# A change to a kernel

A Trainium2 kernel in raw Bass. Each change is traced through the code before it is run; then its result is given, and at the end why.

## The inputs

The reference program's inputs, by name, type and shape:

~~~text
x: float32 [32, 64, 1024]
cond_128: float32 [32, 128]
L0_cond_W0: float32 [128, 128]
L0_cond_b0: float32 [128]
L0_cond_W1: float32 [128, 128]
L0_cond_b1: float32 [128]
L0_cond_W2: float32 [128, 8]
L0_cond_b2: float32 [8]
L0_cond_weight: float32 [8, 64, 64, 1]
L0_cond_bias_k: float32 [8, 64]
L0_ffn_W_base: float32 [1024, 1024]
L0_ffn_gate_W: float32 [8, 1024]
L0_ffn_A: float32 [8, 8, 1024]
L0_ffn_B: float32 [8, 1024, 8]
~~~

## The kernel

This version passes the check below.

~~~python
import concourse.bass as bass
from concourse import mybir
from contextlib import ExitStack
F32 = mybir.dt.float32
F32R = mybir.dt.float32r
U32 = mybir.dt.uint32
I32 = mybir.dt.int32
ACT = mybir.ActivationFunctionType
ALU = mybir.AluOpType
AX = mybir.AxisListType
P = 128
BATCH, CH, D = 32, 64, 1024
TOK = BATCH * CH
TILES = TOK // P
PAIRS = TILES // 2
KC = D // P
K = 8
E, R = 8, 8
ER = E * R
SCALING = 2.0
HID = 128
GZ = E + ER
OG = P // K
NG = CH // OG
G = 3
WIDTH = [364, 366, 366]
FIRST = [0, 364, 730]
NCOL = GZ + D
assert sum(WIDTH) == NCOL
SKIP = [GZ, 0, 0]
OUT0 = [0, WIDTH[0] - GZ, WIDTH[0] - GZ + WIDTH[1]]
OUTN = [WIDTH[0] - GZ, WIDTH[1], WIDTH[2]]
C_EMB, C_W0, C_W1, C_W2 = 0, 32, 160, 288
C_B0, C_B1, C_B2 = 296, 297, 298
C_MLP = 306
C_BK = 306
C_WL = C_BK + P
C_ALL = C_WL + NG * P
PC = 2
PIECES = G * KC // PC
PER_G = KC // PC
def build(nc, x, xt, wext, bt, small, out):
    x_t = x.rearrange("b c h -> (b c) h").rearrange("(t p) h -> t p h", p=P)
    out_t = out.rearrange("b c h -> (b c) h").rearrange("(t p) h -> t p h", p=P)
    with ExitStack() as ctx:
        def sb(name, shape, dt=F32):
            return ctx.enter_context(nc.sbuf_tensor(name, shape, dt))
        def ps(name):
            return ctx.enter_context(nc.psum_tensor(name, [P, 512], F32))
        def sem(name):
            return ctx.enter_context(nc.semaphore(name))
        w_raw = sb("w_raw", [P, KC * NCOL])
        w_hi = sb("w_hi", [P, KC * NCOL], F32R)
        w_lo = sb("w_lo", [P, KC * NCOL], F32R)
        fold = sb("fold", [P, PC * max(WIDTH)])
        w_part = sb("w_part", [P, NCOL])
        part_hi = sb("part_hi", [P, NCOL], F32R)
        part_lo = sb("part_lo", [P, NCOL], F32R)
        w_sum = sb("w_sum", [P, NCOL])
        b_hi = sb("b_hi", [P, D], F32R)
        b_lo = sb("b_lo", [P, D], F32R)
        xt_raw = sb("xt_raw", [P, 2, D])
        xt_hi = sb("xt_hi", [P, 2, D], F32R)
        xt_lo = sb("xt_lo", [P, 2, D], F32R)
        x_nat = sb("x_nat", [P, 2, D])
        z_hi = sb("z_hi", [P, NCOL], F32R)
        z_lo = sb("z_lo", [P, NCOL], F32R)
        out_sb = sb("out_sb", [P, 2, D])
        agg = sb("agg", [P, TILES, CH])
        blk_hi = sb("blk_hi", [P, 2, P], F32R)
        blk_lo = sb("blk_lo", [P, 2, P], F32R)
        bias = sb("bias", [P, TILES])
        par = sb("par", [P, C_ALL])
        act_g = sb("act_g", [P, 2, BATCH])
        ones = sb("ones", [1, BATCH])
        ones_r = sb("ones_r", [P, P], F32R)
        att_max = sb("att_max", [BATCH, 1])
        att_exp = sb("att_exp", [BATCH, K])
        att_sum = sb("att_sum", [BATCH, 1])
        att_inv = sb("att_inv", [BATCH, 1])
        att_rep = sb("att_rep", [BATCH, OG, K])
        att_t = sb("att_t", [P, BATCH])
        att_diag = sb("att_diag", [P, OG, BATCH])
        ident32 = sb("ident32", [BATCH, BATCH])
        group_mask = sb("group_mask", [P, OG])
        ident = sb("ident", [P, P])
        ident_r = sb("ident_r", [P, P], F32R)
        expert_i = sb("expert_i", [P, E], I32)
        expert_no = sb("expert_no", [P, E])
        logits = sb("logits", [P, E])
        z_a = sb("z_a", [P, ER])
        top = sb("top", [P, 8])
        top_at = sb("top_at", [P, 8], U32)
        onehot = sb("onehot", [P, 2, E])
        ratio = sb("ratio", [P, 1])
        denom = sb("denom", [P, 1])
        weight = sb("weight", [P, 2])
        gate_a = sb("gate_a", [P, E])
        gate = sb("gate", [P, E])
        lora = sb("lora", [P, ER])
        lora_split = sb("lora_split", [P, 2, ER], F32R)
        lora_t = sb("lora_t", [P, P], F32R)
        z_ps = [ps(f"z_ps{g}") for g in range(G)]
        o_ps = [ps(f"o_ps{g}") for g in range(G)]
        t_ps = ps("t_ps")
        s_ps = ps("s_ps")
        mlp_loaded = sem("mlp_loaded")
        par_loaded = sem("par_loaded")
        bt_loaded = sem("bt_loaded")
        xt_loaded = [sem("xt_loaded_even"), sem("xt_loaded_odd")]
        xn_loaded = [sem("xn_loaded_even"), sem("xn_loaded_odd")]
        w_loaded = [sem(f"w_loaded{n}") for n in range(PIECES)]
        out_stored = [sem("out_stored_even"), sem("out_stored_odd")]
        consts = sem("consts")
        zeros_ready = sem("zeros_ready")
        expert_ready = sem("expert_ready")
        ident_ready = sem("ident_ready")
        mlp_mm = sem("mlp_mm")
        mlp_g = sem("mlp_g")
        att_step = sem("att_step")
        att_exped = sem("att_exped")
        att_mm = sem("att_mm")
        diag_ready = sem("diag_ready")
        bias_mm = sem("bias_mm")
        bias_ready = sem("bias_ready")
        agg_mm = sem("agg_mm")
        agg_ready = sem("agg_ready")
        w0_hi_ready = sem("w0_hi_ready")
        w_hi_ready = sem("w_hi_ready")
        w_lo_ready = sem("w_lo_ready")
        fold_step = sem("fold_step")
        part_hi_ready = sem("part_hi_ready")
        part_lo_ready = sem("part_lo_ready")
        sum_mm = sem("sum_mm")
        sum_ready = sem("sum_ready")
        b_hi_ready = sem("b_hi_ready")
        b_lo_ready = sem("b_lo_ready")
        x_hi_ready = sem("x_hi_ready")
        x_lo_ready = sem("x_lo_ready")
        x0_hi_ready = sem("x0_hi_ready")
        x01_lo_ready = sem("x01_lo_ready")
        x_biased = sem("x_biased")
        z_done = sem("z_done")
        z_hi_ready = sem("z_hi_ready")
        z_lo_ready = sem("z_lo_ready")
        blk_hi_ready = sem("blk_hi_ready")
        blk_lo_ready = sem("blk_lo_ready")
        o_done = sem("o_done")
        gate_step = sem("gate_step")
        ratio_ready = sem("ratio_ready")
        lora_t_mm = sem("lora_t_mm")
        lora_t_ready = sem("lora_t_ready")
        main_done = sem("main_done")
        evacuated = sem("evacuated")
        GATE_STEPS = 13
        def w_cols(w, g, k):
            at = KC * FIRST[g] + k * WIDTH[g]
            return w[:, at:at + WIDTH[g]]
        def piece(w, n):
            g, q = n // PER_G, n % PER_G
            at = KC * FIRST[g] + q * PC * WIDTH[g]
            return w[:, at:at + PC * WIDTH[g]]
        def z_cols(z, g):
            return z[:, FIRST[g]:FIRST[g] + WIDTH[g]]
        block = ctx.enter_context(nc.Block())
        @block.sync
        def _(sp):
            def load_xt(t, parity):
                sp.dma_start(xt_raw[:, parity, :], xt[t]).then_inc(xt_loaded[parity], 16)
            def load_xn(t, parity):
                sp.dma_start(x_nat[:, parity, :], x_t[t]).then_inc(xn_loaded[parity], 16)
            sp.dma_start(par[:, 0:C_MLP], small[:, 0:C_MLP]).then_inc(mlp_loaded, 16)
            load_xt(0, 0)
            for n in range(PIECES):
                sp.dma_start(piece(w_raw, n), piece(wext, n)).then_inc(w_loaded[n], 16)
                if n == PER_G - 1:
                    sp.dma_start(par[:, C_MLP:C_ALL], small[:, C_MLP:C_ALL]).then_inc(par_loaded, 16)
                if n == 2 * PER_G - 1:
                    load_xt(1, 1)
            for half in range(2):
                sp.dma_start(out_sb[half * ER:(half + 1) * ER, 0, :], bt).then_inc(bt_loaded, 16)
            load_xn(0, 0)
            load_xn(1, 1)
            def step(j, parity, load=True, early=False):
                t = 2 * j + parity
                if load:
                    if early:
                        sp.wait_ge(x01_lo_ready, 2 * t)
                    else:
                        sp.wait_ge(x_lo_ready, t - 2)
                    load_xt(t + 1, 1 - parity)
                sp.wait_ge(evacuated, G * t)
                sp.dma_start(out_t[t - 1], out_sb[:, 1 - parity, :]).then_inc(out_stored[1 - parity], 16)
                if load:
                    load_xn(t + 1, 1 - parity)
            step(0, 1, early=True)
            step(1, 0, early=True)
            step(1, 1)
            with sp.Fori(2, PAIRS - 1) as j:
                step(j, 0)
                step(j, 1)
            step(PAIRS - 1, 0)
            step(PAIRS - 1, 1, load=False)
            for g in range(G):
                sp.wait_ge(evacuated, G * (TILES - 1) + g + 1)
                cols = slice(OUT0[g], OUT0[g] + OUTN[g])
                sp.dma_start(out_t[TILES - 1][:, cols], out_sb[:, 1, cols]).then_inc(out_stored[1], 16)
            sp.wait_ge(out_stored[0], PAIRS * 16)
            sp.wait_ge(out_stored[1], (PAIRS - 1 + G) * 16)
        @block.gpsimd
        def _(pool):
            nc.gpsimd.memset(ones[:, :], 1.0).then_inc(consts, 1)
            nc.gpsimd.memset(ones_r[:, :].bitcast(F32), 1.0).then_inc(zeros_ready, 1)
            nc.gpsimd.memset(ident32[:, :], 0.0).then_inc(consts, 1)
            nc.gpsimd.memset(group_mask[:, :], 1.0).then_inc(consts, 1)
            nc.gpsimd.memset(ident[:, :], 0.0).then_inc(consts, 1)
            nc.gpsimd.memset(blk_hi[:, :, :].bitcast(U32), 0).then_inc(zeros_ready, 1)
            nc.gpsimd.memset(blk_lo[:, :, :].bitcast(U32), 0).then_inc(zeros_ready, 1)
            pool.wait_ge(consts, 4)
            nc.gpsimd.affine_select(out=ident32[:, :], in_=ident32[:, :], compare_op=ALU.not_equal, fill=1.0,
                                    base=0, pattern=[[-1, BATCH]], channel_multiplier=1).then_inc(consts, 1)
            nc.gpsimd.affine_select(out=group_mask[:, :], in_=group_mask[:, :], compare_op=ALU.is_ge, fill=0.0,
                                    base=0, pattern=[[-K, OG]], channel_multiplier=1).then_inc(consts, 1)
            pool.wait_ge(consts, 6)
            nc.gpsimd.affine_select(out=group_mask[:, :], in_=group_mask[:, :], compare_op=ALU.is_ge, fill=0.0,
                                    base=K - 1, pattern=[[K, OG]], channel_multiplier=-1).then_inc(consts, 1)
            nc.gpsimd.affine_select(out=ident[:, :], in_=ident[:, :], compare_op=ALU.not_equal, fill=1.0,
                                    base=0, pattern=[[-1, P]], channel_multiplier=1).then_inc(consts, 1)
            nc.gpsimd.iota(expert_i[:, :], pattern=[[1, E]], base=0, channel_multiplier=0).then_inc(consts, 1)
            pool.wait_ge(consts, 9)
            nc.gpsimd.tensor_copy(expert_no[:, :], expert_i[:, :]).then_inc(expert_ready, 1)
            def x_low(t, parity):
                pool.wait_ge(x_hi_ready, t)
                nc.gpsimd.tensor_tensor(xt_lo[:, parity, :], xt_raw[:, parity, :],
                                        xt_hi[:, parity, :].bitcast(F32), ALU.subtract).then_inc(x_lo_ready, 1)
            def fold_group(g):
                width = PC * WIDTH[g]
                n0 = PER_G * g
                pool.wait_ge(w_loaded[n0], 16)
                for q in range(1, PER_G):
                    pool.wait_ge(w_loaded[n0 + q], 16)
                    if q > 1:
                        pool.wait_ge(fold_step, n0 + q - 1)
                    nc.gpsimd.tensor_tensor(fold[:, 0:width], piece(w_raw, n0) if q == 1 else fold[:, 0:width],
                                            piece(w_raw, n0 + q), ALU.add).then_inc(fold_step, 1)
                pool.wait_ge(fold_step, n0 + PER_G - 1)
                nc.gpsimd.tensor_tensor(z_cols(w_part, g), fold[:, 0:WIDTH[g]], fold[:, WIDTH[g]:width],
                                        ALU.add).then_inc(fold_step, 1)
                pool.wait_ge(part_hi_ready, g + 1)
                nc.gpsimd.tensor_tensor(z_cols(part_lo, g), z_cols(w_part, g), z_cols(part_hi, g).bitcast(F32),
                                        ALU.subtract).then_inc(part_lo_ready, 1)
            def step(j, parity):
                t = 2 * j + parity
                x_low(t + 1, 1 - parity)
            for g in range(G):
                fold_group(g)
            step(0, 1)
            with pool.Fori(1, PAIRS - 1) as j:
                step(j, 0)
                step(j, 1)
            step(PAIRS - 1, 0)
        @block.scalar
        def _(act):
            def x_high(j, parity, first=False):
                t = 2 * j + parity
                act.wait_ge(xt_loaded[parity], (j + 1) * 16)
                if not first:
                    act.wait_ge(z_done, G * (t - 1))
                nc.scalar.activation(xt_hi[:, parity, :], xt_raw[:, parity, :], ACT.Copy).then_inc(x_hi_ready, 1)
            def w_high(n):
                act.wait_ge(w_loaded[n], 16)
                nc.scalar.activation(piece(w_hi, n), piece(w_raw, n), ACT.Copy).then_inc(w_hi_ready, 1)
            def z_high(t, g, first=False):
                act.wait_ge(z_done, G * t + g + 1)
                if not first:
                    act.wait_ge(o_done, G * (t - 1) + g + 1)
                nc.scalar.activation(z_cols(z_hi, g), z_ps[g][:, 0:WIDTH[g]], ACT.Copy).then_inc(z_hi_ready, 1)
            def block_high(t, parity, first=False):
                if not first:
                    act.wait_ge(o_done, G * (t - 1))
                for s in range(2):
                    rows = slice(CH * s, CH * (s + 1))
                    nc.scalar.activation(blk_hi[rows, parity, rows],
                                         agg[rows, bass.ds(t, 1), :].rearrange("p t c -> p (t c)"),
                                         ACT.Copy).then_inc(blk_hi_ready, 1)
            def part_high(g):
                act.wait_ge(fold_step, PER_G * (g + 1))
                nc.scalar.activation(z_cols(part_hi, g), z_cols(w_part, g), ACT.Copy).then_inc(part_hi_ready, 1)
            def sum_copy(g):
                act.wait_ge(sum_mm, g + 1)
                nc.scalar.activation(z_cols(w_sum, g), s_ps[:, 0:WIDTH[g]], ACT.Copy).then_inc(sum_ready, 1)
            def step(j, parity, last=False):
                t = 2 * j + parity
                z_high(t - 1, 2)
                act.wait_ge(lora_t_mm, t)
                nc.scalar.activation(lora_t[:, :], t_ps[:, 0:P], ACT.Copy).then_inc(lora_t_ready, 1)
                if not last:
                    x_high(j + parity, 1 - parity)
                z_high(t, 0)
                block_high(t, parity)
                if last:
                    ratio_exp(t)
                    z_high(t, 1)
                else:
                    z_high(t, 1)
                    ratio_exp(t)
            def ratio_exp(t):
                act.wait_ge(gate_step, GATE_STEPS * t + 3)
                nc.scalar.activation(ratio[:, 0:1], top[:, 0:1], ACT.Exp, bias=top[:, 1:2],
                                     scale=-1.0).then_inc(ratio_ready, 1)
            nc.scalar.preload_act_table(ACT.Gelu)
            act.wait_ge(mlp_loaded, 16)
            for layer, at in ((0, C_B0), (1, C_B1)):
                act.wait_ge(mlp_mm, layer + 1)
                nc.scalar.activation(act_g[:, layer, :], s_ps[:, BATCH * layer:BATCH * (layer + 1)], ACT.Gelu,
                                     bias=par[:, at:at + 1]).then_inc(mlp_g, 1)
            nc.scalar.preload_act_table(ACT.Exp)
            w_high(1)
            act.wait_ge(att_step, 1)
            nc.scalar.activation(att_exp[:, :], s_ps[0:BATCH, 64:64 + K], ACT.Exp, bias=att_max[:, 0:1],
                                 accum_out=att_sum[:, 0:1]).then_inc(att_exped, 1)
            w_high(2)
            w_high(3)
            w_high(4)
            w_high(5)
            z_high(0, 0, first=True)
            part_high(0)
            for g in range(NG):
                act.wait_ge(agg_mm, g + 1)
                src = (o_ps + [t_ps])[g][0:CH, :].rearrange("p (o t s) -> p t o s", o=OG, s=2)[:, :, :, 0]
                nc.scalar.activation(agg[0:CH, :, OG * g:OG * (g + 1)], src, ACT.Copy).then_inc(agg_ready, 1)
                if g < PER_G - 2:
                    w_high(PER_G + g + 2)
            act.wait_ge(zeros_ready, 3)
            act.wait_ge(agg_ready, 2 * NG)
            block_high(0, 0, first=True)
            sum_copy(0)
            for n in range(2 * PER_G, PIECES):
                w_high(n)
                if n == 2 * PER_G + 1:
                    z_high(0, 1, first=True)
            x_high(0, 1, first=True)
            part_high(1)
            act.wait_ge(consts, 8)
            nc.scalar.activation(ident_r[:, :], ident[:, :], ACT.Copy).then_inc(ident_ready, 1)
            ratio_exp(0)
            act.wait_ge(bt_loaded, 32)
            nc.scalar.activation(b_hi[:, :], out_sb[:, 0, :], ACT.Copy).then_inc(b_hi_ready, 1)
            z_high(0, 2, first=True)
            act.wait_ge(lora_t_mm, 1)
            nc.scalar.activation(lora_t[:, :], t_ps[:, 0:P], ACT.Copy).then_inc(lora_t_ready, 1)
            sum_copy(1)
            x_high(1, 0)
            part_high(2)
            block_high(1, 1, first=True)
            z_high(1, 0)
            sum_copy(2)
            z_high(1, 1)
            ratio_exp(1)
            with act.Fori(1, PAIRS - 1) as j:
                step(j, 0)
                step(j, 1)
            step(PAIRS - 1, 0)
            step(PAIRS - 1, 1, last=True)
            act.wait_ge(lora_t_mm, TILES)
            nc.scalar.activation(lora_t[:, :], t_ps[:, 0:P], ACT.Copy).then_inc(lora_t_ready, 1)
            z_high(TILES - 1, 2)
        @block.vector
        def _(dve):
            def x_low(t, half):
                cols = slice(half * D // 2, (half + 1) * D // 2)
                nc.vector.tensor_tensor(xt_lo[:, t, cols], xt_raw[:, t, cols],
                                        xt_hi[:, t, cols].bitcast(F32), ALU.subtract).then_inc(x01_lo_ready, 1)
            def w_low(n):
                dve.wait_ge(w0_hi_ready if n == 0 else w_hi_ready, max(n, 1))
                nc.vector.tensor_tensor(piece(w_lo, n), piece(w_raw, n), piece(w_hi, n).bitcast(F32),
                                        ALU.subtract).then_inc(w_lo_ready, 1)
            def z_low(t, g):
                dve.wait_ge(z_hi_ready, G * t + g + 1)
                nc.vector.tensor_tensor(z_cols(z_lo, g), z_ps[g][:, 0:WIDTH[g]], z_cols(z_hi, g).bitcast(F32),
                                        ALU.subtract).then_inc(z_lo_ready, 1)
            def block_low(t, parity):
                dve.wait_ge(blk_hi_ready, 2 * t + 2)
                for s in range(2):
                    rows = slice(CH * s, CH * (s + 1))
                    nc.vector.tensor_tensor(blk_lo[rows, parity, rows],
                                            agg[rows, bass.ds(t, 1), :].rearrange("p t c -> p (t c)"),
                                            blk_hi[rows, parity, rows].bitcast(F32),
                                            ALU.subtract).then_inc(blk_lo_ready, 1)
            def x_bias(j, parity, cols=slice(0, D)):
                t = 2 * j + parity
                dve.wait_ge(xn_loaded[parity], (j + 1) * 16)
                nc.vector.scalar_tensor_tensor(x_nat[:, parity, cols], w_sum[:, GZ + cols.start:GZ + cols.stop],
                                               bias[:, bass.ds(t, 1)], x_nat[:, parity, cols],
                                               ALU.mult, ALU.add).then_inc(x_biased, 1)
            def gating(t, first=False):
                base = GATE_STEPS * t
                dve.wait_ge(o_done, G * t + 1)
                nc.vector.scalar_tensor_tensor(logits[:, :], w_sum[:, 0:E], bias[:, bass.ds(t, 1)],
                                               o_ps[0][:, 0:E], ALU.mult, ALU.add).then_inc(gate_step, 1)
                dve.wait_ge(gate_step, base + 1)
                nc.vector.scalar_tensor_tensor(z_a[:, :], w_sum[:, E:GZ], bias[:, bass.ds(t, 1)],
                                               o_ps[0][:, E:GZ], ALU.mult, ALU.add).then_inc(gate_step, 1)
                nc.vector.max(top[:, :], logits[:, :]).then_inc(gate_step, 1)
                dve.wait_ge(ratio_ready, t + 1)
                nc.vector.tensor_scalar(denom[:, :], ratio[:, :], 1.0, 1.0 / SCALING,
                                        ALU.add, ALU.mult).then_inc(gate_step, 1)
                nc.vector.max_index(top_at[:, :], top[:, :], logits[:, :]).then_inc(gate_step, 1)
                dve.wait_ge(gate_step, base + 4)
                nc.vector.reciprocal(weight[:, 0:1], denom[:, :]).then_inc(gate_step, 1)
                dve.wait_ge(gate_step, base + 5)
                nc.vector.tensor_tensor(onehot[:, :, :], expert_no[:, None, :].to_broadcast([P, 2, E]),
                                        top_at[:, 0:2, None].to_broadcast([P, 2, E]),
                                        ALU.is_equal).then_inc(gate_step, 1)
                dve.wait_ge(gate_step, base + 6)
                nc.vector.tensor_tensor(weight[:, 1:2], weight[:, 0:1], ratio[:, :],
                                        ALU.mult).then_inc(gate_step, 1)
                dve.wait_ge(gate_step, base + 7)
                nc.vector.tensor_scalar(gate_a[:, :], onehot[:, 0, :], weight[:, 0:1], None,
                                        ALU.mult).then_inc(gate_step, 1)
                dve.wait_ge(gate_step, base + 9)
                nc.vector.scalar_tensor_tensor(gate[:, :], onehot[:, 1, :], weight[:, 1:2], gate_a[:, :],
                                               ALU.mult, ALU.add).then_inc(gate_step, 1)
                dve.wait_ge(gate_step, base + 10)
                nc.vector.tensor_tensor(lora[:, :].rearrange("p (e r) -> p e r", r=R),
                                        z_a[:, :].rearrange("p (e r) -> p e r", r=R),
                                        gate[:, :, None].to_broadcast([P, E, R]),
                                        ALU.mult).then_inc(gate_step, 1)
                dve.wait_ge(gate_step, base + 11)
                nc.vector.tensor_copy(lora_split[:, 0, :], lora[:, :]).then_inc(gate_step, 1)
                dve.wait_ge(gate_step, base + 12)
                nc.vector.tensor_tensor(lora_split[:, 1, :], lora[:, :], lora_split[:, 0, :].bitcast(F32),
                                        ALU.subtract).then_inc(gate_step, 1)
            def add_out(j, parity, first=False, groups=range(G)):
                t = 2 * j + parity
                dve.wait_ge(x_biased, t + G)
                if not first:
                    dve.wait_ge(out_stored[parity], j * 16)
                for g in groups:
                    cols = slice(OUT0[g], OUT0[g] + OUTN[g])
                    dve.wait_ge(main_done, G * t + g + 1)
                    nc.vector.tensor_tensor(out_sb[:, parity, cols], o_ps[g][:, SKIP[g]:SKIP[g] + OUTN[g]],
                                            x_nat[:, parity, cols], ALU.add).then_inc(evacuated, 1)
            def step(j, parity, early=False, last=False):
                t = 2 * j + parity
                z_low(t - 1, 2)
                x_bias(j, parity)
                z_low(t, 0)
                block_low(t, parity)
                add_out(j - 1 + parity, 1 - parity, first=early)
                if last:
                    gating(t)
                    z_low(t, 1)
                else:
                    z_low(t, 1)
                    gating(t)
            dve.wait_ge(xt_loaded[0], 16)
            nc.vector.tensor_copy(xt_hi[:, 0, :], xt_raw[:, 0, :]).then_inc(x0_hi_ready, 1)
            dve.wait_ge(x0_hi_ready, 1)
            x_low(0, 0)
            dve.wait_ge(w_loaded[0], 16)
            nc.vector.tensor_copy(piece(w_hi, 0), piece(w_raw, 0)).then_inc(w0_hi_ready, 1)
            w_low(0)
            x_low(0, 1)
            dve.wait_ge(mlp_mm, 3)
            nc.vector.tensor_reduce(att_max[:, 0:1], s_ps[0:BATCH, 64:64 + K], AX.X, ALU.max,
                                    negate=True).then_inc(att_step, 1)
            w_low(1)
            dve.wait_ge(att_exped, 1)
            nc.vector.reciprocal(att_inv[:, :], att_sum[:, :]).then_inc(att_step, 1)
            dve.wait_ge(att_step, 2)
            nc.vector.tensor_scalar(att_rep[:, :, :], att_exp[:, None, :].to_broadcast([BATCH, OG, K]),
                                    att_inv[:, 0:1], None, ALU.mult).then_inc(att_step, 1)
            w_low(2)
            w_low(3)
            dve.wait_ge(att_mm, 1)
            nc.vector.tensor_copy(att_t[:, :], s_ps[:, 96:96 + BATCH]).then_inc(att_step, 1)
            dve.wait_ge(att_step, 4)
            dve.wait_ge(consts, 7)
            nc.vector.tensor_tensor(att_diag[:, :, :], group_mask[:, :, None].to_broadcast([P, OG, BATCH]),
                                    att_t[:, None, :].to_broadcast([P, OG, BATCH]),
                                    ALU.mult).then_inc(diag_ready, 1)
            w_low(PER_G)
            w_low(PER_G + 1)
            dve.wait_ge(bias_mm, 1)
            for s in range(2):
                rows = slice(CH * s, CH * (s + 1))
                src = s_ps[rows, 128:128 + BATCH].rearrange("p (t s) -> p t s", s=2)[:, :, s]
                nc.vector.tensor_copy(bias[rows, :], src).then_inc(bias_ready, 1)
            z_low(0, 0)
            for g in range(NG):
                dve.wait_ge(agg_mm, g + 1)
                src = (o_ps + [t_ps])[g][CH:P, :].rearrange("p (o t s) -> p t o s", o=OG, s=2)[:, :, :, 1]
                nc.vector.tensor_copy(agg[CH:P, :, OG * g:OG * (g + 1)], src).then_inc(agg_ready, 1)
                if g < PER_G - 2:
                    w_low(PER_G + g + 2)
            block_low(0, 0)
            for n in range(2 * PER_G, PIECES):
                w_low(n)
                if n == 2 * PER_G + 1:
                    z_low(0, 1)
            dve.wait_ge(x_hi_ready, 1)
            x_low(1, 0)
            x_low(1, 1)
            dve.wait_ge(expert_ready, 1)
            dve.wait_ge(bias_ready, 2)
            dve.wait_ge(sum_ready, 1)
            gating(0)
            dve.wait_ge(b_hi_ready, 1)
            nc.vector.tensor_tensor(b_lo[:, :], out_sb[:, 0, :], b_hi[:, :].bitcast(F32),
                                    ALU.subtract).then_inc(b_lo_ready, 1)
            z_low(0, 2)
            block_low(1, 1)
            z_low(1, 0)
            for g in range(G):
                cols = slice(OUT0[g], OUT0[g] + OUTN[g])
                dve.wait_ge(sum_ready, g + 1)
                x_bias(0, 0, cols)
                dve.wait_ge(x_biased, g + 1)
                dve.wait_ge(main_done, g + 1)
                nc.vector.tensor_tensor(out_sb[:, 0, cols], o_ps[g][:, SKIP[g]:SKIP[g] + OUTN[g]],
                                        x_nat[:, 0, cols], ALU.add).then_inc(evacuated, 1)
            x_bias(0, 1)
            z_low(1, 1)
            gating(1)
            step(1, 0, early=True)
            step(1, 1)
            with dve.Fori(2, PAIRS - 1) as j:
                step(j, 0)
                step(j, 1)
            step(PAIRS - 1, 0)
            step(PAIRS - 1, 1, last=True)
            add_out(PAIRS - 1, 1, groups=range(G - 1))
            z_low(TILES - 1, G - 1)
            add_out(PAIRS - 1, 1, groups=range(G - 1, G))
        @block.tensor
        def _(pe):
            def z_group(t, parity, g, chunks=range(KC), by_piece=False, first=False):
                if not first:
                    pe.wait_ge(z_lo_ready, G * (t - 1) + g + 1)
                for k in chunks:
                    if by_piece and k % PC == 0:
                        pe.wait_ge(w_lo_ready, PER_G * g + k // PC + 1)
                    hi = xt_hi[:, parity, k * P:(k + 1) * P]
                    lo = xt_lo[:, parity, k * P:(k + 1) * P]
                    dst = z_ps[g][:, 0:WIDTH[g]]
                    nc.tensor.matmul(dst, hi, w_cols(w_hi, g, k), start=(k == 0), stop=False)
                    nc.tensor.matmul(dst, hi, w_cols(w_lo, g, k), start=False, stop=False)
                    last = nc.tensor.matmul(dst, lo, w_cols(w_hi, g, k), start=False, stop=(k == KC - 1))
                if k == KC - 1:
                    last.then_inc(z_done, 1)
            def o_group(t, parity, g, first=False):
                pe.wait_ge(z_hi_ready, G * t + g + 1)
                if g == 0:
                    pe.wait_ge(blk_lo_ready, 2 * (t + 1))
                if not first:
                    pe.wait_ge(evacuated, G * (t - 1) + g + 1)
                dst = o_ps[g][:, 0:WIDTH[g]]
                nc.tensor.matmul(dst, blk_hi[:, parity, :], z_cols(z_hi, g), start=True, stop=False,
                                 skip_group_check=True)
                nc.tensor.matmul(dst, blk_lo[:, parity, :], z_cols(z_hi, g), start=False, stop=False,
                                 skip_group_check=True)
                pe.wait_ge(z_lo_ready, G * t + g + 1)
                nc.tensor.matmul(dst, blk_hi[:, parity, :], z_cols(z_lo, g), start=False, stop=False,
                                 skip_group_check=True).then_inc(o_done, 1)
            def lora_groups(t, groups=range(G)):
                pe.wait_ge(lora_t_ready, t + 1)
                for g in groups:
                    cols = slice(OUT0[g], OUT0[g] + OUTN[g])
                    dst = o_ps[g][:, SKIP[g]:SKIP[g] + OUTN[g]]
                    nc.tensor.matmul(dst, lora_t[:, :], b_hi[:, cols], start=False, stop=False,
                                     skip_group_check=True)
                    nc.tensor.matmul(dst, lora_t[:, :], b_lo[:, cols], start=False, stop=True,
                                     skip_group_check=True).then_inc(main_done, 1)
            def transpose_lora(t):
                pe.wait_ge(gate_step, GATE_STEPS * (t + 1))
                nc.tensor.matmul(t_ps[:, 0:P], lora_split[:, :, :].rearrange("p a c -> p (a c)"), ident_r[:, :],
                                 start=True, stop=True).then_inc(lora_t_mm, 1)
            def step(j, parity):
                t = 2 * j + parity
                pe.wait_ge(x_lo_ready, t - 1)
                z_group(t, parity, 0)
                o_group(t - 1, 1 - parity, 2)
                lora_groups(t - 1)
                z_group(t, parity, 1)
                o_group(t, parity, 0)
                z_group(t, parity, 2)
                o_group(t, parity, 1)
                transpose_lora(t)
            def row_sums(g):
                if g > 0:
                    pe.wait_ge(sum_ready, g)
                pe.wait_ge(part_lo_ready, g + 1)
                nc.tensor.matmul(s_ps[:, 0:WIDTH[g]], ones_r[:, :], z_cols(part_hi, g), start=True, stop=False)
                nc.tensor.matmul(s_ps[:, 0:WIDTH[g]], ones_r[:, :], z_cols(part_lo, g),
                                 start=False, stop=True).then_inc(sum_mm, 1)
            def warm(n):
                for _ in range(n):
                    nc.tensor.matmul(t_ps[:, :], ones_r[:, :], ones_r[:, None, :].to_broadcast([P, 4, P]),
                                     start=True, stop=True)
            pe.wait_ge(zeros_ready, 1)
            warm(5)
            pe.wait_ge(mlp_loaded, 16)
            nc.tensor.matmul(s_ps[:, 0:BATCH], par[:, C_W0:C_W0 + HID], par[:, C_EMB:C_EMB + BATCH],
                             start=True, stop=True).then_inc(mlp_mm, 1)
            warm(1)
            pe.wait_ge(mlp_g, 1)
            nc.tensor.matmul(s_ps[:, BATCH:2 * BATCH], par[:, C_W1:C_W1 + HID], act_g[:, 0, :],
                             start=True, stop=True).then_inc(mlp_mm, 1)
            warm(2)
            pe.wait_ge(mlp_g, 2)
            pe.wait_ge(consts, 1)
            nc.tensor.matmul(s_ps[0:BATCH, 64:64 + K], act_g[:, 1, :], par[:, C_W2:C_W2 + K],
                             start=True, stop=False)
            nc.tensor.matmul(s_ps[0:BATCH, 64:64 + K], ones[:, :], par[0:1, C_B2:C_B2 + K],
                             start=False, stop=True).then_inc(mlp_mm, 1)
            warm(3)
            pe.wait_ge(x01_lo_ready, 1)
            z_group(0, 0, 0, chunks=range(PC), by_piece=True, first=True)
            pe.wait_ge(att_step, 3)
            pe.wait_ge(consts, 5)
            nc.tensor.matmul(s_ps[:, 96:96 + BATCH], att_rep[:, :, :].rearrange("b o k -> b (o k)"),
                             ident32[:, :], start=True, stop=True).then_inc(att_mm, 1)
            z_group(0, 0, 0, chunks=range(PC, KC // 2), by_piece=True, first=True)
            pe.wait_ge(x01_lo_ready, 2)
            z_group(0, 0, 0, chunks=range(KC // 2, KC), by_piece=True, first=True)
            pe.wait_ge(att_step, 4)
            pe.wait_ge(par_loaded, 16)
            nc.tensor.matmul(s_ps[:, 128:128 + BATCH], par[0:K, C_BK:C_BK + P], att_t[0:K, :],
                             start=True, stop=True).then_inc(bias_mm, 1)
            pe.wait_ge(diag_ready, 1)
            for g in range(NG):
                nc.tensor.matmul((o_ps + [t_ps])[g][:, :], par[:, C_WL + P * g:C_WL + P * (g + 1)],
                                 att_diag[:, :, :].rearrange("p o b -> p (o b)"),
                                 start=True, stop=True).then_inc(agg_mm, 1)
            pe.wait_ge(bias_ready, 2)
            pe.wait_ge(zeros_ready, 1)
            row_sums(0)
            z_group(0, 0, 1, by_piece=True, first=True)
            pe.wait_ge(agg_ready, 2 * NG)
            o_group(0, 0, 0, first=True)
            z_group(0, 0, 2, by_piece=True, first=True)
            o_group(0, 0, 1, first=True)
            row_sums(1)
            pe.wait_ge(x01_lo_ready, 4)
            z_group(1, 1, 0, chunks=range(KC // 2))
            pe.wait_ge(ident_ready, 1)
            transpose_lora(0)
            z_group(1, 1, 0, chunks=range(KC // 2, KC), first=True)
            o_group(0, 0, 2, first=True)
            pe.wait_ge(b_lo_ready, 1)
            lora_groups(0)
            z_group(1, 1, 1, chunks=range(KC // 2))
            row_sums(2)
            z_group(1, 1, 1, chunks=range(KC // 2, KC), first=True)
            o_group(1, 1, 0)
            z_group(1, 1, 2)
            o_group(1, 1, 1)
            transpose_lora(1)
            with pe.Fori(1, PAIRS - 1) as j:
                step(j, 0)
                step(j, 1)
            step(PAIRS - 1, 0)
            t = TILES - 1
            pe.wait_ge(x_lo_ready, t - 1)
            z_group(t, 1, 0)
            o_group(t - 1, 0, 2)
            lora_groups(t - 1)
            z_group(t, 1, 1, chunks=range(KC // 2))
            o_group(t, 1, 0)
            z_group(t, 1, 1, chunks=range(KC // 2, KC), first=True)
            z_group(t, 1, 2, chunks=range(KC // 2))
            o_group(t, 1, 1)
            transpose_lora(t)
            z_group(t, 1, 2, chunks=range(KC // 2, KC - 2), first=True)
            lora_groups(t, groups=range(G - 1))
            z_group(t, 1, 2, chunks=range(KC - 2, KC), first=True)
            o_group(t, 1, G - 1)
            lora_groups(t, groups=range(G - 1, G))
def kernel(**inputs):
    import numpy as np
    import concourse.bacc as bacc
    from concourse import mybir as mb
    from concourse.bass_utils import run_bass_kernel_spmd
    a = {k: np.asarray(v) for k, v in inputs.items()}
    wt = np.concatenate([a["L0_ffn_gate_W"], a["L0_ffn_A"].reshape(ER, D), a["L0_ffn_W_base"]], axis=0).T
    wt = wt.reshape(KC, P, NCOL).transpose(1, 0, 2)
    wext = np.concatenate([wt[:, :, f:f + n].reshape(P, KC * n) for f, n in zip(FIRST, WIDTH)], axis=1)
    bt = a["L0_ffn_B"].transpose(0, 2, 1).reshape(ER, D)
    small = np.zeros((P, C_ALL), np.float32)
    small[:, C_EMB:C_EMB + BATCH] = a["cond_128"].T
    small[:, C_W0:C_W0 + HID] = a["L0_cond_W0"]
    small[:, C_W1:C_W1 + HID] = a["L0_cond_W1"]
    small[:, C_W2:C_W2 + K] = a["L0_cond_W2"]
    small[:, C_B0] = a["L0_cond_b0"]
    small[:, C_B1] = a["L0_cond_b1"]
    small[0, C_B2:C_B2 + K] = a["L0_cond_b2"]
    for s in range(2):
        small[0:K, C_BK + CH * s:C_BK + CH * (s + 1)] = a["L0_cond_bias_k"]
    wl = a["L0_cond_weight"].reshape(K, NG, OG, CH).transpose(2, 0, 1, 3)
    wl = wl.reshape(P, NG, 1, CH)
    small[:, C_WL:C_ALL] = np.concatenate([wl, wl], axis=2).reshape(P, NG * P)
    xt = a["x"].reshape(TILES, P, KC, P).transpose(0, 3, 2, 1).reshape(TILES, P, D)
    nc = bacc.Bacc("TRN2", target_bir_lowering=False, num_devices=1)
    arrays = {"x_in": a["x"], "xt_in": xt, "wext_in": wext, "bt_in": bt, "small_in": small}
    arrays = {k: np.ascontiguousarray(v) for k, v in arrays.items()}
    aps = [nc.dram_tensor(k, v.shape, mb.dt.from_np(v.dtype), kind="ExternalInput").ap() for k, v in arrays.items()]
    out = nc.dram_tensor("out_0", (BATCH, CH, D), mb.dt.float32, kind="ExternalOutput").ap()
    build(nc, *aps, out)
    r = run_bass_kernel_spmd(nc, [arrays], core_ids=[0])
    return r.results[0]["out_0"]
~~~

## The check

Each version is built for the chip and then run in the instruction-level simulator with its race detector on. The run must end, and the outputs must be finite and agree with the reference within bounds. A version can fail by a data race, a semaphore race, a deadlock, NaN or inf, wrong values, a read of memory that it has not written, or a refusal by the build. The simulator fills memory that was never written with NaN and refuses most reads of bytes that still belong to an earlier tile.

## Change 1, to the kernel above

~~~diff
--- before.py
+++ after.py
@@ -30,6 +30,8 @@
 SKIP = [GZ, 0, 0]
 OUT0 = [0, WIDTH[0] - GZ, WIDTH[0] - GZ + WIDTH[1]]
 OUTN = [WIDTH[0] - GZ, WIDTH[1], WIDTH[2]]
+PART0 = [0, 184]
+PARTN = [184, WIDTH[G - 1] - 184]
 C_EMB, C_W0, C_W1, C_W2 = 0, 32, 160, 288
 C_B0, C_B1, C_B2 = 296, 297, 298
 C_MLP = 306
@@ -107,6 +109,7 @@
         mlp_loaded = sem("mlp_loaded")
         par_loaded = sem("par_loaded")
         bt_loaded = sem("bt_loaded")
+        x0_loaded = [sem("x0_loaded_first"), sem("x0_loaded_second")]
         xt_loaded = [sem("xt_loaded_even"), sem("xt_loaded_odd")]
         xn_loaded = [sem("xn_loaded_even"), sem("xn_loaded_odd")]
         w_loaded = [sem(f"w_loaded{n}") for n in range(PIECES)]
@@ -160,8 +163,15 @@
             g, q = n // PER_G, n % PER_G
             at = KC * FIRST[g] + q * PC * WIDTH[g]
             return w[:, at:at + PC * WIDTH[g]]
+        def x_half(half):
+            return slice(half * D // 2, (half + 1) * D // 2)
         def z_cols(z, g):
             return z[:, FIRST[g]:FIRST[g] + WIDTH[g]]
+        def last_part(z, part):
+            at = FIRST[G - 1] + PART0[part]
+            return z[:, at:at + PARTN[part]]
+        def last_part_ps(banks, part):
+            return banks[G - 1][:, PART0[part]:PART0[part] + PARTN[part]]
         block = ctx.enter_context(nc.Block())
         @block.sync
         def _(sp):
@@ -170,8 +180,10 @@
             def load_xn(t, parity):
                 sp.dma_start(x_nat[:, parity, :], x_t[t]).then_inc(xn_loaded[parity], 16)
             sp.dma_start(par[:, 0:C_MLP], small[:, 0:C_MLP]).then_inc(mlp_loaded, 16)
-            load_xt(0, 0)
             for n in range(PIECES):
+                if n < 2:
+                    cols = x_half(n)
+                    sp.dma_start(xt_raw[:, 0, cols], xt[0][:, cols]).then_inc(x0_loaded[n], 16)
                 sp.dma_start(piece(w_raw, n), piece(wext, n)).then_inc(w_loaded[n], 16)
                 if n == PER_G - 1:
                     sp.dma_start(par[:, C_MLP:C_ALL], small[:, C_MLP:C_ALL]).then_inc(par_loaded, 16)
@@ -202,7 +214,7 @@
             step(PAIRS - 1, 0)
             step(PAIRS - 1, 1, load=False)
             for g in range(G):
-                sp.wait_ge(evacuated, G * (TILES - 1) + g + 1)
+                sp.wait_ge(evacuated, G * (TILES - 1) + g + 1 + g // (G - 1))
                 cols = slice(OUT0[g], OUT0[g] + OUTN[g])
                 sp.dma_start(out_t[TILES - 1][:, cols], out_sb[:, 1, cols]).then_inc(out_stored[1], 16)
             sp.wait_ge(out_stored[0], PAIRS * 16)
@@ -233,11 +245,18 @@
                 pool.wait_ge(x_hi_ready, t)
                 nc.gpsimd.tensor_tensor(xt_lo[:, parity, :], xt_raw[:, parity, :],
                                         xt_hi[:, parity, :].bitcast(F32), ALU.subtract).then_inc(x_lo_ready, 1)
+            def attention_diagonal():
+                pool.wait_ge(att_step, 4)
+                nc.gpsimd.tensor_tensor(att_diag[:, :, :], group_mask[:, :, None].to_broadcast([P, OG, BATCH]),
+                                        att_t[:, None, :].to_broadcast([P, OG, BATCH]),
+                                        ALU.mult).then_inc(diag_ready, 1)
             def fold_group(g):
                 width = PC * WIDTH[g]
                 n0 = PER_G * g
                 pool.wait_ge(w_loaded[n0], 16)
                 for q in range(1, PER_G):
+                    if g == 0 and q == PER_G - 1:
+                        attention_diagonal()
                     pool.wait_ge(w_loaded[n0 + q], 16)
                     if q > 1:
                         pool.wait_ge(fold_step, n0 + q - 1)
@@ -252,8 +271,9 @@
             def step(j, parity):
                 t = 2 * j + parity
                 x_low(t + 1, 1 - parity)
-            for g in range(G):
-                fold_group(g)
+            fold_group(0)
+            fold_group(1)
+            fold_group(2)
             step(0, 1)
             with pool.Fori(1, PAIRS - 1) as j:
                 step(j, 0)
@@ -263,7 +283,7 @@
         def _(act):
             def x_high(j, parity, first=False):
                 t = 2 * j + parity
-                act.wait_ge(xt_loaded[parity], (j + 1) * 16)
+                act.wait_ge(xt_loaded[parity], (j + parity) * 16)
                 if not first:
                     act.wait_ge(z_done, G * (t - 1))
                 nc.scalar.activation(xt_hi[:, parity, :], xt_raw[:, parity, :], ACT.Copy).then_inc(x_hi_ready, 1)
@@ -324,21 +344,23 @@
             w_high(4)
             w_high(5)
             z_high(0, 0, first=True)
-            part_high(0)
             for g in range(NG):
                 act.wait_ge(agg_mm, g + 1)
-                src = (o_ps + [t_ps])[g][0:CH, :].rearrange("p (o t s) -> p t o s", o=OG, s=2)[:, :, :, 0]
-                nc.scalar.activation(agg[0:CH, :, OG * g:OG * (g + 1)], src, ACT.Copy).then_inc(agg_ready, 1)
+                for s in range(2):
+                    rows = slice(CH * s, CH * (s + 1))
+                    src = (o_ps + [t_ps])[g][rows, :].rearrange("p (o t s) -> p t o s", o=OG, s=2)[:, :, :, s]
+                    nc.scalar.activation(agg[rows, :, OG * g:OG * (g + 1)], src, ACT.Copy).then_inc(agg_ready, 1)
                 if g < PER_G - 2:
                     w_high(PER_G + g + 2)
             act.wait_ge(zeros_ready, 3)
             act.wait_ge(agg_ready, 2 * NG)
             block_high(0, 0, first=True)
-            sum_copy(0)
+            part_high(0)
             for n in range(2 * PER_G, PIECES):
                 w_high(n)
-                if n == 2 * PER_G + 1:
+                if n == 2 * PER_G + 2:
                     z_high(0, 1, first=True)
+            sum_copy(0)
             x_high(0, 1, first=True)
             part_high(1)
             act.wait_ge(consts, 8)
@@ -351,11 +373,11 @@
             nc.scalar.activation(lora_t[:, :], t_ps[:, 0:P], ACT.Copy).then_inc(lora_t_ready, 1)
             sum_copy(1)
             x_high(1, 0)
-            part_high(2)
             block_high(1, 1, first=True)
             z_high(1, 0)
+            part_high(2)
+            z_high(1, 1)
             sum_copy(2)
-            z_high(1, 1)
             ratio_exp(1)
             with act.Fori(1, PAIRS - 1) as j:
                 step(j, 0)
@@ -364,11 +386,15 @@
             step(PAIRS - 1, 1, last=True)
             act.wait_ge(lora_t_mm, TILES)
             nc.scalar.activation(lora_t[:, :], t_ps[:, 0:P], ACT.Copy).then_inc(lora_t_ready, 1)
-            z_high(TILES - 1, 2)
+            act.wait_ge(z_done, G * TILES)
+            act.wait_ge(o_done, G * (TILES - 1))
+            for part in range(2):
+                nc.scalar.activation(last_part(z_hi, part), last_part_ps(z_ps, part),
+                                     ACT.Copy).then_inc(z_hi_ready, 1)
         @block.vector
         def _(dve):
             def x_low(t, half):
-                cols = slice(half * D // 2, (half + 1) * D // 2)
+                cols = x_half(half)
                 nc.vector.tensor_tensor(xt_lo[:, t, cols], xt_raw[:, t, cols],
                                         xt_hi[:, t, cols].bitcast(F32), ALU.subtract).then_inc(x01_lo_ready, 1)
             def w_low(n):
@@ -454,17 +480,21 @@
                 else:
                     z_low(t, 1)
                     gating(t)
-            dve.wait_ge(xt_loaded[0], 16)
-            nc.vector.tensor_copy(xt_hi[:, 0, :], xt_raw[:, 0, :]).then_inc(x0_hi_ready, 1)
-            dve.wait_ge(x0_hi_ready, 1)
+            def x0_high(half):
+                cols = x_half(half)
+                dve.wait_ge(x0_loaded[half], 16)
+                nc.vector.tensor_copy(xt_hi[:, 0, cols], xt_raw[:, 0, cols]).then_inc(x0_hi_ready, 1)
+                dve.wait_ge(x0_hi_ready, half + 1)
+            x0_high(0)
             x_low(0, 0)
             dve.wait_ge(w_loaded[0], 16)
             nc.vector.tensor_copy(piece(w_hi, 0), piece(w_raw, 0)).then_inc(w0_hi_ready, 1)
             w_low(0)
-            x_low(0, 1)
             dve.wait_ge(mlp_mm, 3)
             nc.vector.tensor_reduce(att_max[:, 0:1], s_ps[0:BATCH, 64:64 + K], AX.X, ALU.max,
                                     negate=True).then_inc(att_step, 1)
+            x0_high(1)
+            x_low(0, 1)
             w_low(1)
             dve.wait_ge(att_exped, 1)
             nc.vector.reciprocal(att_inv[:, :], att_sum[:, :]).then_inc(att_step, 1)
@@ -472,32 +502,22 @@
             nc.vector.tensor_scalar(att_rep[:, :, :], att_exp[:, None, :].to_broadcast([BATCH, OG, K]),
                                     att_inv[:, 0:1], None, ALU.mult).then_inc(att_step, 1)
             w_low(2)
-            w_low(3)
             dve.wait_ge(att_mm, 1)
             nc.vector.tensor_copy(att_t[:, :], s_ps[:, 96:96 + BATCH]).then_inc(att_step, 1)
-            dve.wait_ge(att_step, 4)
-            dve.wait_ge(consts, 7)
-            nc.vector.tensor_tensor(att_diag[:, :, :], group_mask[:, :, None].to_broadcast([P, OG, BATCH]),
-                                    att_t[:, None, :].to_broadcast([P, OG, BATCH]),
-                                    ALU.mult).then_inc(diag_ready, 1)
+            w_low(3)
             w_low(PER_G)
-            w_low(PER_G + 1)
             dve.wait_ge(bias_mm, 1)
             for s in range(2):
                 rows = slice(CH * s, CH * (s + 1))
                 src = s_ps[rows, 128:128 + BATCH].rearrange("p (t s) -> p t s", s=2)[:, :, s]
                 nc.vector.tensor_copy(bias[rows, :], src).then_inc(bias_ready, 1)
             z_low(0, 0)
-            for g in range(NG):
-                dve.wait_ge(agg_mm, g + 1)
-                src = (o_ps + [t_ps])[g][CH:P, :].rearrange("p (o t s) -> p t o s", o=OG, s=2)[:, :, :, 1]
-                nc.vector.tensor_copy(agg[CH:P, :, OG * g:OG * (g + 1)], src).then_inc(agg_ready, 1)
-                if g < PER_G - 2:
-                    w_low(PER_G + g + 2)
+            for n in range(PER_G + 1, 2 * PER_G):
+                w_low(n)
             block_low(0, 0)
             for n in range(2 * PER_G, PIECES):
                 w_low(n)
-                if n == 2 * PER_G + 1:
+                if n == 2 * PER_G + 2:
                     z_low(0, 1)
             dve.wait_ge(x_hi_ready, 1)
             x_low(1, 0)
@@ -509,10 +529,7 @@
             dve.wait_ge(b_hi_ready, 1)
             nc.vector.tensor_tensor(b_lo[:, :], out_sb[:, 0, :], b_hi[:, :].bitcast(F32),
                                     ALU.subtract).then_inc(b_lo_ready, 1)
-            z_low(0, 2)
-            block_low(1, 1)
-            z_low(1, 0)
-            for g in range(G):
+            def first_tile_out(g):
                 cols = slice(OUT0[g], OUT0[g] + OUTN[g])
                 dve.wait_ge(sum_ready, g + 1)
                 x_bias(0, 0, cols)
@@ -520,9 +537,15 @@
                 dve.wait_ge(main_done, g + 1)
                 nc.vector.tensor_tensor(out_sb[:, 0, cols], o_ps[g][:, SKIP[g]:SKIP[g] + OUTN[g]],
                                         x_nat[:, 0, cols], ALU.add).then_inc(evacuated, 1)
-            x_bias(0, 1)
+            z_low(0, 2)
+            block_low(1, 1)
+            z_low(1, 0)
+            first_tile_out(0)
+            first_tile_out(1)
             z_low(1, 1)
             gating(1)
+            first_tile_out(2)
+            x_bias(0, 1)
             step(1, 0, early=True)
             step(1, 1)
             with dve.Fori(2, PAIRS - 1) as j:
@@ -531,8 +554,15 @@
             step(PAIRS - 1, 0)
             step(PAIRS - 1, 1, last=True)
             add_out(PAIRS - 1, 1, groups=range(G - 1))
-            z_low(TILES - 1, G - 1)
-            add_out(PAIRS - 1, 1, groups=range(G - 1, G))
+            for part in range(2):
+                dve.wait_ge(z_hi_ready, G * TILES + part)
+                nc.vector.tensor_tensor(last_part(z_lo, part), last_part_ps(z_ps, part),
+                                        last_part(z_hi, part).bitcast(F32), ALU.subtract).then_inc(z_lo_ready, 1)
+            for part in range(2):
+                cols = slice(OUT0[G - 1] + PART0[part], OUT0[G - 1] + PART0[part] + PARTN[part])
+                dve.wait_ge(o_done, G * TILES + part)
+                nc.vector.tensor_tensor(out_sb[:, 1, cols], last_part_ps(o_ps, part),
+                                        x_nat[:, 1, cols], ALU.add).then_inc(evacuated, 1)
         @block.tensor
         def _(pe):
             def z_group(t, parity, g, chunks=range(KC), by_piece=False, first=False):
@@ -616,12 +646,11 @@
                              start=False, stop=True).then_inc(mlp_mm, 1)
             warm(3)
             pe.wait_ge(x01_lo_ready, 1)
-            z_group(0, 0, 0, chunks=range(PC), by_piece=True, first=True)
+            z_group(0, 0, 0, chunks=range(KC // 2), by_piece=True, first=True)
             pe.wait_ge(att_step, 3)
             pe.wait_ge(consts, 5)
             nc.tensor.matmul(s_ps[:, 96:96 + BATCH], att_rep[:, :, :].rearrange("b o k -> b (o k)"),
                              ident32[:, :], start=True, stop=True).then_inc(att_mm, 1)
-            z_group(0, 0, 0, chunks=range(PC, KC // 2), by_piece=True, first=True)
             pe.wait_ge(x01_lo_ready, 2)
             z_group(0, 0, 0, chunks=range(KC // 2, KC), by_piece=True, first=True)
             pe.wait_ge(att_step, 4)
@@ -633,10 +662,9 @@
                 nc.tensor.matmul((o_ps + [t_ps])[g][:, :], par[:, C_WL + P * g:C_WL + P * (g + 1)],
                                  att_diag[:, :, :].rearrange("p o b -> p (o b)"),
                                  start=True, stop=True).then_inc(agg_mm, 1)
+            z_group(0, 0, 1, by_piece=True, first=True)
             pe.wait_ge(bias_ready, 2)
-            pe.wait_ge(zeros_ready, 1)
             row_sums(0)
-            z_group(0, 0, 1, by_piece=True, first=True)
             pe.wait_ge(agg_ready, 2 * NG)
             o_group(0, 0, 0, first=True)
             z_group(0, 0, 2, by_piece=True, first=True)
@@ -650,10 +678,9 @@
             o_group(0, 0, 2, first=True)
             pe.wait_ge(b_lo_ready, 1)
             lora_groups(0)
-            z_group(1, 1, 1, chunks=range(KC // 2))
+            z_group(1, 1, 1)
+            o_group(1, 1, 0)
             row_sums(2)
-            z_group(1, 1, 1, chunks=range(KC // 2, KC), first=True)
-            o_group(1, 1, 0)
             z_group(1, 1, 2)
             o_group(1, 1, 1)
             transpose_lora(1)
@@ -675,8 +702,21 @@
             z_group(t, 1, 2, chunks=range(KC // 2, KC - 2), first=True)
             lora_groups(t, groups=range(G - 1))
             z_group(t, 1, 2, chunks=range(KC - 2, KC), first=True)
-            o_group(t, 1, G - 1)
-            lora_groups(t, groups=range(G - 1, G))
+            pe.wait_ge(evacuated, G * t)
+            for b, start in ((b_hi, True), (b_lo, False)):
+                nc.tensor.matmul(o_ps[G - 1][:, 0:WIDTH[G - 1]], lora_t[:, :], b[:, OUT0[G - 1]:D], start=start,
+                                 stop=False, skip_group_check=True)
+            for part in range(2):
+                dst = last_part_ps(o_ps, part)
+                pe.wait_ge(z_hi_ready, G * TILES + part)
+                nc.tensor.matmul(dst, blk_hi[:, 1, :], last_part(z_hi, part), start=False, stop=False,
+                                 skip_group_check=True)
+                nc.tensor.matmul(dst, blk_lo[:, 1, :], last_part(z_hi, part), start=False, stop=False,
+                                 skip_group_check=True)
+            for part in range(2):
+                pe.wait_ge(z_lo_ready, G * TILES + part)
+                nc.tensor.matmul(last_part_ps(o_ps, part), blk_hi[:, 1, :], last_part(z_lo, part), start=False,
+                                 stop=True, skip_group_check=True).then_inc(o_done, 1)
 def kernel(**inputs):
     import numpy as np
     import concourse.bacc as bacc
~~~

### Trace

1. The diff, in order.
 - Constants `PART0`, `PARTN` = [184, 182]; semaphores `x0_loaded[0..1]`; helpers `x_half`, `last_part`, `last_part_ps`.
 - SP: tile 0 of `xt_raw` loads in two halves. The last store waits one `evacuated` higher.
 - Pool: `att_diag` is now made inside `fold_group(0)`.
 - ACT: the `xt_loaded` threshold changes; both halves of `agg` are copied; `part_high`, `sum_copy` and `z_high` calls move; the last `z_hi` group is written in two parts.
 - DVE: `x0_high` by halves; `att_diag` and `agg` removed; `first_tile_out` split around `gating(1)`; last tile in two parts.
 - PE: prologue reordered; the last `o_ps[2]` group is rebuilt with lora first, then parts.

2. Halved tile 0. Is each byte present before use? `x0_high(0)` waits on `x0_loaded[0]`, copies columns 0..511, then waits `x0_hi_ready` 1 before `x_low(0, 0)`. PE waits `x01_lo_ready` 1 and runs chunks 0..3, exactly 512 columns. Chunks 4..7 follow `x01_lo_ready` 2. SP overwrites slot 0 after `x01_lo_ready` 2, so both halves have been read.

3. `act.wait_ge(xt_loaded[parity], (j + parity) * 16)`. Tile 0 no longer counts on the even semaphore. Tile 2 needs 16, tile 4 needs 32, tile 14 needs 112. Odd tiles keep (j + 1) * 16. The thresholds match.

4. `att_diag` on Pool. `group_mask` is complete by `pool.wait_ge(consts, 9)`; `att_t` is written with `att_step` reaching 4, which Pool waits for. All operands are SBUF, so GpSimd may take them. Can the wait form a cycle? `att_step` 4 needs `att_mm`, which needs PE chunks 0..3, hence `w_lo_ready` 2, hence `w_high(1)` and `w_low(1)`. None needs Pool's third fold. `fold_step` still reaches 4, since `diag_ready` is separate.

5. `agg`. ACT now produces all 8 increments (NG = 4, two each). `block_high(0, 0)` waits 8; DVE reads `agg` after `blk_hi_ready` 2, and ACT waited on `agg_ready` before that. PE's first overwrite of `o_ps[0]` waits `agg_ready` 8. The removed DVE waits leave no uncovered reader.

6. Prologue cycle search. PE: agg matmuls, z group 1, `row_sums(0)`. Group 1 needs `w_lo_ready` 5..8; ACT issues `w_high(6)` and `(7)` after agg_mm 1 and 2, already issued. `row_sums(0)` needs `part_lo_ready` 1, supplied after `part_high(0)`, which ACT reaches after `block_high(0, 0)`. `z_high(0, 1)` follows `w_high(10)` and needs z_done 2, which precedes `row_sums(0)` on PE. `sum_copy(0)` then gets `sum_mm` 1. No loop closes. The overwrite of `s_ps` waits `bias_ready` 2; the dropped `zeros_ready` wait repeats the one before `warm(5)`.

7. Second tile. DVE `z_low(1, 0)` needs z_hi_ready 4, then `first_tile_out(0)` gives evacuated 1, which `o_group(1, 1, 0)` needs. That gives o_done 4. `row_sums(2)` needs `part_lo_ready` 3; ACT has `part_high(2)` before `z_high(1, 1)` and `sum_copy(2)`. `gating(1)` waits `ratio_ready` 2, coming after `sum_copy(2)`, whose PE work is independent of gating. `first_tile_out(2)` then gives evacuated 3 before PE's `o_group(1, 1, 2)`. `x_biased` is 3, then 4, as `add_out` of tile 1 expects. Apart from the even `xt_loaded` of step 3, the reordered prologue leaves the counts that the loops wait on unchanged at loop entry.

8. Last-tile counts. Before the parts, `z_hi_ready`, `z_lo_ready`, `o_done` and `evacuated` each stand at 47. The parts bring 48 and 49; every consumer asks for `G * TILES + part`. SP asks evacuated 46, 47, 49. ACT's overwrite waits z_done 48 and o_done 45, the last reader of the old `z_hi`.

9. Last-tile arithmetic. The `b_hi` matmul has start=True over 366 columns after evacuated 45 and `lora_t_ready` 16. By the Trainium skill's PSUM page, it clears the bank's bits and sets them on its columns; all later matmuls accumulate. OUT0[2] = 658 and 1024 - 658 = 366. Each part receives hi·hi, lo·hi, hi·lo and both lora products. The values are right if the accesses are clean.

10. Are the part accesses separated by bank? On `z_ps[2]`, ACT reads columns 0..183, increments to 48, and immediately reads 184..365. DVE waits only `z_hi_ready` 48, then reads columns 0..183 through `last_part_ps(z_ps, part)`. Nothing orders this with ACT's second read. Both touch all four quadrants of one 2 KiB bank.

11. On `o_ps[2]`, PE increments `o_done` to 48 after part 0. Once z_lo_ready is 49, it writes columns 184..365. DVE waits `o_done` 48 and reads columns 0..183 for `out_sb`. DVE's two `z_lo` instructions precede this read, so nothing holds PE's part-1 matmul back; PE's order places it right after part 0. No semaphore orders that write with the read. The bytes are disjoint, but the bank and quadrants are the same. The Trainium skill, "PSUM — Partial Sum Buffer", states that two engines on one bank × quadrant at once collide, even at disjoint columns and even read against read.

12. Did the old lines have this overlap? The old DVE `z_low` followed ACT's whole-group read, and the old `add_out` followed `main_done` of the whole group. The old `agg` split used rows 0..63 and 64..127, different quadrants. The overlap is therefore new.

13. Weighing. Byte ranges, counts and progress all close. The remaining fault is the unordered sharing of banks `z_ps[2]` and `o_ps[2]` at the tail. A byte-only detector would let it through, but the check counts a PSUM bank conflict as a race. The forecast is a data race at the last tile, with real doubt about the detector's granularity.

Verdict before the run: it fails with a data race (chance of passing: 45 in 100).

### Result

The version failed with a data race.

~~~text
PsumBankConflict: PSUM bank conflict (core 0): DVE READ(z_ps2) and the earlier Activation READ(z_ps2) both use PSUM bank 2, partitions 0-31, and nothing orders them: the earlier instruction is Activation instruction #158 and engine DVE is only synchronized with Activation instructions through #157.
Prior Instruction I-485 : ACT Activation out=[dt.float32r@z_hi_set+914:[[1096, 128], [1, 182]]] in=[dt.float32@z_ps2_set+184:[[512, 128], [1, 182]], 0, 1, 0] func=ActivationFunctionType.Copy  update:S[z_hi_ready]++1
Current Instruction I-1028 : DVE TensorTensor wait:S[z_hi_ready]>=48 out=[dt.float32r@z_lo_set+730:[[1096, 128], [1, 184]]] in=[dt.float32@z_ps2_set:[[512, 128], [1, 184]], dt.float32@z_hi_set+730:[[1096, 128], [1, 184]]] op=AluOpType.subtract  update:S[z_lo_ready]++1
~~~

## Trying a fix

Steps 10 and 11 found both overlaps. The message shows the first: DVE I-1028 waits z_hi_ready>=48, while ACT I-485, instruction #158, still reads z_ps2 columns from 184. DVE needs 49 there, and o_done 49 before reading o_ps[2]; raising those two waits keeps the split ACT and PE work.

~~~diff
--- before.py
+++ after.py
@@ -556,10 +556,10 @@
             add_out(PAIRS - 1, 1, groups=range(G - 1))
             for part in range(2):
-                dve.wait_ge(z_hi_ready, G * TILES + part)
+                dve.wait_ge(z_hi_ready, G * TILES + 1)
                 nc.vector.tensor_tensor(last_part(z_lo, part), last_part_ps(z_ps, part),
                                         last_part(z_hi, part).bitcast(F32), ALU.subtract).then_inc(z_lo_ready, 1)
             for part in range(2):
                 cols = slice(OUT0[G - 1] + PART0[part], OUT0[G - 1] + PART0[part] + PARTN[part])
-                dve.wait_ge(o_done, G * TILES + part)
+                dve.wait_ge(o_done, G * TILES + 1)
                 nc.vector.tensor_tensor(out_sb[:, 1, cols], last_part_ps(o_ps, part),
                                         x_nat[:, 1, cols], ALU.add).then_inc(evacuated, 1)
~~~

ACT's two reads of z_ps[2] now end before DVE's first, and PE's last write to o_ps[2] ends before DVE reads it. Both counts reach 49 without DVE's later work: ACT needs only z_done 48 and o_done 45, and PE needs z_lo_ready 49, given before the o_done wait. No cycle arises. The remaining risk is another conflict in the reordered prologue, where bank handovers and counts appear closed. Chance of passing: 91 in 100.

The patched version passed the check.

The pass confirms both waits of 49 together; the patched version was not run on a chip, and no run tested the `o_done` line alone. The patch cures the fault and gives up two overlaps: DVE's first subtract with ACT's second read, and DVE's first output add with PE's last matmul. The forecast's "ACT needs only z_done 48 and o_done 45" leaves out `act.wait_ge(lora_t_mm, TILES)`, which comes first. The passing run reported no other fault.

## Why change 1 failed

The deciding rule is in the Trainium skill's PSUM page: two engines must be kept apart by bank and quadrant, reads against reads included. Before the change, one increment stood for a whole group, so DVE's last reads of `z_ps[2]` and `o_ps[2]` followed the other engine's last access to that bank.

A chip would be harmed where the accesses overlap: the page reports `PSUM_COLLISION` and wrong data for a ScalarE read against a VectorE read. This kernel was not run on one.

The trace in hindsight. The forecast of a data race was right. Step 10 decided it: it names the reported pair, the wait value and the shared bank. The result settles step 13's doubt about granularity: the detector tracks banks and reports read against read with disjoint columns. The failing run stopped before step 11's overlap on `o_ps[2]`, so no run reported that one; it rests on the printed code and the same rule, and the patched version closes it too. The pass agrees with steps 2 to 9, whose prologue code, counts and last-tile arithmetic the patched version keeps.

To carry over. When a PSUM bank's work is split into column parts with one increment per part, check whether the consumer of part 0 can touch the bank while another engine handles part 1 in the same 32-partition quadrants. Disjoint columns do not separate them, and neither does the fact that both only read.
